# A change to a kernel

A Trainium2 kernel in Tile for eight cores. Each change is traced through the code before it is run; then its result is given, and at the end why.

## The inputs

From the reference program:

~~~python
kernel_name = 'mk_seq_postln_d1_jaxref_r2_9bd3cb'
~~~

The reference program's inputs, by name, type and shape, before any split over the cores:

~~~text
L0_attn_x: bfloat16 [4, 2048, 512]
L0_attn_band_importance: bfloat16 [1, 1024]
L0_attn_Wq: bfloat16 [512, 512]
L0_attn_bq: bfloat16 [512]
L0_attn_Wk: bfloat16 [512, 512]
L0_attn_bk: bfloat16 [512]
L0_attn_Wv: bfloat16 [512, 512]
L0_attn_bv: bfloat16 [512]
L0_attn_Wo: bfloat16 [512, 512]
L0_attn_bo: bfloat16 [512]
L0_attn_gamma: bfloat16 [512]
L0_attn_beta: bfloat16 [512]
L0_ffn_weight: bfloat16 [512, 512]
~~~

## The kernel

This version passes the check below.

~~~python
import numpy as np
from contextlib import ExitStack
from concourse import mybir
import concourse.bass as bass
BF = mybir.dt.bfloat16
F16 = mybir.dt.float16
I32 = mybir.dt.int32
F32 = mybir.dt.float32
ACT = mybir.ActivationFunctionType
OP = mybir.AluOpType
AX = mybir.AxisListType
ET = mybir.EngineType
D = 512
L = 2048
LB = 1024
HG = 4
KT = 16
QBS = [(0, 256), (256, 256), (512, 256), (768, 128), (896, 128)]
SCALE = 1.0 / float(np.sqrt(32.0))
EPS = 1e-5
RND = 192.0
RS = 1.0 / float(np.sqrt(512.0))
def input_shard_spec():
    return {"L0_attn_x": (("core_a", "core_b"), None, None)}
def _hadamard():
    h = np.array([[1.0]])
    while h.shape[0] < D:
        h = np.block([[h, h], [h, -h]])
    return h
class Jobs:
    STEP = 1810
    def __init__(self):
        self.items = []
        self.now = 0
        self.budget = 0
        self.done = set()
        self.dve = 0
        self.bank = 0
        self.holder = None
        self.spent = 0
    def add(self, name, gen, lane=None, cost=525, after=0):
        self.items.append([name, gen, after, lane, cost])
    def _step(self, item, used=0):
        item = self.holder or item
        try:
            pe, evac, *more = next(item[1])
        except StopIteration:
            self.done.add(item[0]); print("JOB", item[0], self.now/1000)
            self.items.remove(item)
            return 0
        self.spent += pe
        if evac is None:
            self.holder = item
            item[4] = pe
            return pe
        self.holder = None
        rest, item[4] = more
        self.dve = max(self.dve, self.now + used + pe) + evac
        if pe:
            self.bank = self.dve + 150
        self.dve += rest
        item[2] = self.dve + 150
        return pe
    def new_step(self, budget):
        self.budget = budget
    def pull(self):
        self.now += self.STEP / 2
        used = 0
        while True:
            lanes, pick, at = set(), None, self.now + used
            if self.holder:
                if self.holder[4] <= self.budget:
                    pick = self.holder
            elif self.dve - at <= 1200:
                for it in self.items:
                    if it[3] is not None and it[3] in lanes:
                        continue
                    if it[2] <= at and (not it[4] or self.bank <= at and it[4] <= self.budget):
                        pick = it
                        break
                    lanes.add(it[3])
            if pick is None:
                break
            pe = self._step(pick, used)
            used += pe
            self.budget -= pe
    def need(self, name):
        while name not in self.done:
            self._step(next(it for it in self.items if it[0] == name))
    def flush(self):
        while self.items:
            self._step(self.items[0])
def kernel(tc, ins, outs):
    nc = tc.nc
    x = ins["L0_attn_x"]
    out = outs[0][:, :, :].flatten_outer_dims().rearrange("(r i p) d -> i p r d", r=8, p=128)
    ident_d = nc.inline_tensor(np.eye(128).astype(mybir.dt.np(BF)), name="ident_c")
    had_d = nc.inline_tensor(_hadamard().astype(mybir.dt.np(F16)), name="hada_c")
    with ExitStack() as st:
        E = st.enter_context
        cst = E(tc.sbuf_pool(name="cst", bufs=1))
        pp = E(tc.sbuf_pool(name="pp", bufs=12))
        wk = E(tc.sbuf_pool(name="wk", bufs=1))
        sm = E(tc.sbuf_pool(name="sm", bufs=4))
        gt = E(tc.sbuf_pool(name="gt", bufs=2))
        S_ps = E(tc.psum_pool(name="S_ps", bufs=3))
        A_ps = E(tc.psum_pool(name="A_ps", bufs=1))
        X_ps = E(tc.psum_pool(name="X_ps", bufs=1))
        E(tc.manual_schedule(engines={ET.PE, ET.Activation, ET.DVE, ET.Pool, ET.SP}))
        V, A, G, T = nc.vector, nc.scalar, nc.gpsimd, nc.tensor
        ident = cst.tile([128, 128], BF, name="ident")
        xr = cst.tile([128, 8, D], BF, name="xr")
        wf = cst.tile([128, 4, D], BF, name="wf")
        mwork = gt.tile([128, 8, D], BF, name="every")
        bcol = cst.tile([128, 3, 4], BF, name="bcol")
        wT = {n: cst.tile([128, 4, D], BF, name="wT_" + n) for n in "kqvof"}
        xT = cst.tile([128, 4, L], BF, name="xT")
        wkey = {"k": "L0_attn_Wk", "q": "L0_attn_Wq", "v": "L0_attn_Wv", "o": "L0_attn_Wo"}
        half = nc.sync.partition_id() % 2
        start = [half * 1024, 1024 - half * 1024]
        def load_wT(n, a, b):
            nc.sync.dma_start_transpose(out=wT[n][:, :, a:b], in_=ins[wkey[n]][a:b, :])
        def load_xT(a, b):
            o, r = a // 1024, a % 1024
            nc.sync.dma_start_transpose(out=xT[:, :, a:b], in_=x[0, bass.ds(start[o] + r, b - a), :])
        nc.scalar.dma_start(out=ident[:], in_=ident_d[:, :])
        wkq = gt.tile([128, 8, D], BF, name="every")
        for i, n in enumerate("kqv"):
            nc.scalar.dma_start(out=wkq[:, i, :], in_=ins[wkey[n]][0:128, :])
        work = mwork[0:1, 0:3, :].rearrange("p a d -> p (a d)")
        nc.gpsimd.dma_start(out=work[:, 0:LB], in_=ins["L0_attn_band_importance"][:, :])
        for i, nm in enumerate(("L0_attn_bk", "L0_attn_bq", "L0_attn_bv")):
            nc.gpsimd.dma_start(out=bcol[:, i, :], in_=ins[nm][:].rearrange("(c p) -> p c", p=128))
        ident16 = cst.tile([128, 128], F16, name="ident16")
        load_xT(0, 256)
        load_xT(256, 512)
        load_xT(512, 1024)
        load_xT(1024, 1536)
        load_xT(1536, 2048)
        for n in "kqv":
            load_wT(n, 128, 512)
        load_wT("o", 0, 512)
        nc.sync.dma_start(out=wf[:], in_=ins["L0_ffn_weight"][:, :].rearrange("(c p) d -> p c d", p=128))
        nc.sync.dma_start(out=xr[:], in_=x[0, bass.ds(start[0], 1024), :].rearrange("(t p) d -> p t d", p=128))
        hada_t = cst.tile([128, 4, D], F16, name="hada_t")
        nc.sync.dma_start(out=hada_t[:], in_=had_d[:, :].rearrange("(c p) d -> p c d", p=128))
        bc = cst.tile([128, 3, D], BF, name="bc")
        gamma, beta, bo_b = bc[:, 0, :], bc[:, 1, :], bc[:, 2, :]
        for i, nm in enumerate(("L0_attn_gamma", "L0_attn_beta", "L0_attn_bo")):
            nc.sync.dma_start(out=bc[:, i, :], in_=ins[nm][:].rearrange("(a d) -> a d", a=1).broadcast_to([128, D]))
        kT = cst.tile([128, HG, L], BF, name="kT")
        qT = cst.tile([128, HG, 1024], BF, name="qT")
        v = cst.tile([128, KT, 16, 33], BF, name="v")
        mcol = cst.tile([128, KT], F32, name="mcol")
        one = cst.tile([1, 1], BF, name="one")
        G.memset(one[:], 1.0)
        G.tensor_copy(ident16[:], ident[:])
        bqk = cst.tile([128, 2, 4], F32, name="bqk")
        wide = [False]
        def side(dt):
            if wide[0]:
                t = S_ps.tile([128, 1024], F32, name="S")
                f = t[:, 0:512]
            else:
                t = X_ps.tile([128, 512], F32, name="side")
                f = t[:, :]
            return f if dt == F32 else f.bitcast(dt)
        def f_tr(oc):
            def g():
                ps = side(BF)
                for c in range(4):
                    T.transpose(ps[:, c * 128:(c + 1) * 128], wf[:, oc, c * 128:(c + 1) * 128], ident[:])
                V.tensor_copy(wT["f"][:, :, oc * 128:(oc + 1) * 128], ps[:, 0:512].rearrange("p (c k) -> p c k", c=4))
                yield 280, 330, 0, 0
            return g()
        def proj_job(n, hg, a, b, act=False):
            dst, bi = (kT, 0) if n == "k" else (qT, 1)
            def g():
                ps = side(F32)[:, 0:b - a]
                for c in range(4):
                    T.matmul(ps, lhsT=wT[n][:, c, hg * 128:(hg + 1) * 128], rhs=xT[:, c, a:b], start=c == 0, stop=c == 3)
                    if c == 1 and b - a == 512:
                        yield 525, None
                if act:
                    A.activation(dst[:, hg, a:b], ps, ACT.Identity, bias=bqk[:, bi, hg:hg + 1])
                else:
                    V.tensor_scalar(dst[:, hg, a:b], ps, bqk[:, bi, hg:hg + 1], None, op0=OP.add)
                yield b - a, 600, 0, 0
            return g()
        def v_job(hg, k4):
            def g():
                ps = side(F32)
                for i in range(4):
                    kt = k4 * 4 + i
                    for c in range(4):
                        T.matmul(ps[:, i * 128:(i + 1) * 128], lhsT=xT[:, c, kt * 128:(kt + 1) * 128], rhs=wT["v"][:, c, hg * 128:(hg + 1) * 128], start=c == 0, stop=c == 3)
                    if i == 1:
                        yield 550, None
                V.tensor_tensor(v[:, k4 * 4:(k4 + 1) * 4, hg * 4:(hg + 1) * 4, 0:32], ps.rearrange("p (i h d) -> p i h d", i=4, h=4),
                                mcol[:, k4 * 4:(k4 + 1) * 4].unsqueeze(2).unsqueeze(3).broadcast_to([128, 4, 4, 32]), op=OP.mult)
                yield 550, 600, 0, 0
            return g()
        keep = mwork[0:1, 5:7, :].rearrange("p a d -> p (a d)")
        def mask_top():
            top = cst.tile([1, 8], BF, name="top8")
            G.memset(work[:, LB:LB + 8], 3.0e38)
            V.max(out=top[:], in_=work[:, 0:LB])
            V.memset(top[:, 3:8], 3.0e38)
            V.match_replace(out=work[:, 0:LB + 8], in_to_replace=top[:], in_values=work[:, 0:LB + 8], imm_value=-3.3e38)
            V.tensor_scalar(keep, work[:, 0:LB], -3.2e38, None, op0=OP.is_gt)
        def mask_job():
            ps = side(F32)
            for kt in range(8):
                T.matmul(ps[:, kt:kt + 1], lhsT=keep[:, kt * 128:(kt + 1) * 128], rhs=one[:], start=True, stop=True)
            mnat = cst.tile([128, 24], F32, name="mnat")
            V.memset(mnat[:], 1.0)
            V.tensor_copy(mnat[:, 0:8], ps[:, 0:8])
            V.tensor_copy(mnat[:, 16:24], ps[:, 0:8])
            hv = V.partition_id() % 2
            V.tensor_copy(mcol[:], mnat[:, bass.ds(hv * 8, 16)])
            G.tensor_copy(v[:, :, :, 32], mcol[:].unsqueeze(2).broadcast_to([128, KT, 16]))
            yield 560, 600, 300, 0
        J = Jobs()
        wide[0] = True
        junk = cst.tile([128, 512], BF, name="junk")
        V.memset(junk[:], 0.0)
        jexp = sm.tile([128, 1], F32, name="jexp")
        A.activation(jexp[:], junk[:, 0:1], ACT.Exp)
        acc = [A_ps.tile([128, 512], F32, name="acc")]
        def warm(n):
            for _ in range(n):
                T.matmul(acc[0][:, 264:512], lhsT=ident[:], rhs=junk[:, 0:248], start=True, stop=True, skip_group_check=True)
        def w_first(i, n):
            ps = side(BF)
            for c in range(4):
                T.transpose(ps[:, c * 128:(c + 1) * 128], wkq[:, i, c * 128:(c + 1) * 128], ident[:])
            A.copy(wT[n][:, :, 0:128], ps[:, 0:512].rearrange("p (c k) -> p c k", c=4))
        for _ in range(5):
            T.matmul(acc[0][:], lhsT=junk[:, 0:128], rhs=junk[:], start=True, stop=True)
        w_first(0, "k")
        w_first(1, "q")
        warm(4)
        G.tensor_copy(bqk[:], bcol[:, 0:2, :])
        mask_top()
        for g in (proj_job("k", 0, 0, 256, True), proj_job("q", 0, 0, 256, True)):
            for _ in g:
                pass
        w_first(2, "v")
        warm(2)
        J.add("k0a", proj_job("k", 0, 256, 512))
        J.done.add("k00")
        J.add("mask", mask_job())
        J.add("v00", v_job(0, 0))
        J.add("k01", proj_job("k", 0, 512, 1024))
        J.add("v01", v_job(0, 1))
        J.add("k02", proj_job("k", 0, 1024, 1536))
        J.add("v02", v_job(0, 2))
        J.add("k03", proj_job("k", 0, 1536, 2048))
        J.add("v03", v_job(0, 3))
        J.add("q0b", proj_job("q", 0, 256, 512))
        J.add("q0c", proj_job("q", 0, 512, 1024))
        for hg in range(1, 4):
            J.add("k%d0" % hg, proj_job("k", hg, 0, 512))
            J.add("q%da" % hg, proj_job("q", hg, 0, 512))
            J.add("v%d0" % hg, v_job(hg, 0))
            for i in range(1, 4):
                J.add("k%d%d" % (hg, i), proj_job("k", hg, i * 512, (i + 1) * 512))
                J.add("v%d%d" % (hg, i), v_job(hg, i))
            J.add("q%dc" % hg, proj_job("q", hg, 512, 1024))
        cb = cst.tile([128, D], F32, name="cb")
        def o_job():
            bvr = wk.tile([128, 4, 128], BF, name="cT0")
            G.tensor_copy(bvr[:], bcol[:, 2, :].unsqueeze(2).broadcast_to([128, 4, 128]))
            ps = side(F32)
            for c in range(4):
                T.matmul(ps, lhsT=bvr[:, c, :], rhs=wT["o"][:, c, :], start=c == 0, stop=c == 3)
            V.tensor_tensor(cb[:], ps, bo_b, op=OP.add)
            yield 1050, 600, 0, 0
        def f_job():
            for oc in range(4):
                wq = wf
                s = sm.tile([128, 4], F32, name="fs")
                V.tensor_reduce(s[:, 0:1], wq[:, oc, :], axis=AX.X, op=OP.add, apply_absolute_value=True)
                V.tensor_scalar(s[:, 1:2], s[:, 0:1], 1.0 / D, 1e-5, op0=OP.mult, op1=OP.max)
                V.tensor_scalar(s[:, 2:3], s[:, 1:2], 0.5, None, op0=OP.mult)
                V.tensor_scalar(s[:, 3:4], s[:, 1:2], -0.5, None, op0=OP.mult)
                a = wk.tile([128, D], BF, name="qq0")
                b = wk.tile([128, D], BF, name="qq1")
                V.tensor_scalar(a[:], wq[:, oc, :], s[:, 2:3], s[:, 1:2], op0=OP.is_gt, op1=OP.mult)
                V.tensor_scalar(b[:], wq[:, oc, :], s[:, 3:4], s[:, 1:2], op0=OP.is_lt, op1=OP.mult)
                V.tensor_tensor(wq[:, oc, :], a[:], b[:], op=OP.subtract)
                yield 0, 0, 2400, 280
                yield from f_tr(oc)
        J.add("o", o_job(), cost=800, after=45000)
        J.add("f", f_job(), cost=0, after=45000)
        ctx = {}
        tail = [False]
        def rstd(mv):
            r = sm.tile([128, 4], F32, name="rstd")
            V.tensor_scalar(r[:, 0:1], mv[:, 1:2], EPS, None, op0=OP.add)
            V.tensor_scalar(r[:, 1:2], mv[:, 1:2], EPS, -0.5, op0=OP.add, op1=OP.mult)
            V.tensor_scalar(r[:, 2:3].bitcast(I32), r[:, 0:1].bitcast(I32), -0.5, float(0x5F3759DF), op0=OP.mult, op1=OP.add)
            for _ in range(2):
                V.scalar_tensor_tensor(r[:, 3:4], r[:, 2:3], r[:, 1:2], r[:, 2:3], op0=OP.mult, op1=OP.mult)
                V.scalar_tensor_tensor(r[:, 2:3], r[:, 3:4], 1.5, r[:, 2:3], op0=OP.add, op1=OP.mult)
            return r[:, 2:3]
        def stats(src, nm):
            s6 = sm.tile([128, 6], F32, name="s6")
            mv = sm.tile([128, 2], F32, name=nm)
            V.bn_stats(out=s6[:], in_=src)
            V.bn_aggr(out=mv[:], in_=s6[:])
            return mv
        def post_job(t, cx, off):
            i = t % 3
            def w(shape, dt, nm):
                return wk.tile(shape, dt, name=nm + str(i))
            xb, xc = w([128, D], F32, "xb"), w([128, D], F32, "xc")
            G.tensor_tensor(xc[:], xr[:, t, :], cb[:], op=OP.add)
            G.tensor_tensor(xb[:], xr[:, t, :], beta, op=OP.add)
            ps = side(BF)
            for c in range(4):
                T.transpose(ps[:, c * 128:(c + 1) * 128], cx[:, off, c * 128:(c + 1) * 128], ident[:])
            cT = w([128, 4, 128], BF, "cT")
            V.tensor_copy(cT[:], ps[:, 0:512].rearrange("p (c k) -> p c k", c=4))
            yield 280, 330, 0, 525
            ps = side(F32)
            for c in range(4):
                T.matmul(ps, lhsT=cT[:, c, :], rhs=wT["o"][:, c, :], start=c == 0, stop=c == 3)
                if c == 1:
                    yield 525, None
            y = w([128, D], F32, "y")
            V.tensor_tensor(y[:], ps, xc[:], op=OP.add)
            mv1 = stats(y[:], "mv1")
            r1 = rstd(mv1)
            yield 525, 600, 2000, 0
            V.scalar_tensor_tensor(y[:], y[:], mv1[:, 0:1], gamma, op0=OP.subtract, op1=OP.mult)
            z = w([128, D], F32, "z")
            V.scalar_tensor_tensor(z[:], y[:], r1, xb[:], op0=OP.mult, op1=OP.add)
            mv2 = stats(z[:], "mv2")
            yield 0, 0, 2100, 0
            r2 = rstd(mv2)
            x1 = w([128, D], F16, "x1")
            V.tensor_scalar(x1[:], z[:], mv2[:, 0:1], r2, op0=OP.subtract, op1=OP.mult)
            yield 0, 0, 1700, 280
            ps = side(F16)
            for c in range(4):
                T.transpose(ps[:, c * 128:(c + 1) * 128], x1[:, c * 128:(c + 1) * 128], ident16[:])
            zT = w([128, 4, 128], F16, "zT")
            V.tensor_copy(zT[:], ps[:, 0:512].rearrange("p (c k) -> p c k", c=4))
            yield 280, 330, 0, 525
            f = sm.tile([128, 4], F32, name="f4")
            ps = side(F32)
            for c in range(4):
                T.matmul(ps, lhsT=zT[:, c, :], rhs=hada_t[:, c, :], start=c == 0, stop=c == 3)
                if c == 1:
                    yield 525, None
            V.tensor_reduce(f[:, 0:1], ps, axis=AX.X, op=OP.max, apply_absolute_value=True)
            V.tensor_scalar(f[:, 1:2], f[:, 0:1], RS, 1e-5, op0=OP.mult, op1=OP.max)
            V.reciprocal(f[:, 2:3], f[:, 1:2])
            V.tensor_scalar(f[:, 2:3], f[:, 2:3], 7.0 * RS, None, op0=OP.mult)
            qq = w([128, D], BF, "qq")
            V.tensor_scalar(qq[:], ps, f[:, 2:3], RND, op0=OP.mult, op1=OP.add)
            V.tensor_scalar(f[:, 3:4], f[:, 1:2], 1.0 / 7.0, None, op0=OP.mult)
            yield 525, 1900, 100, 280
            ps = side(BF)
            for c in range(4):
                T.transpose(ps[:, c * 128:(c + 1) * 128], qq[:, c * 128:(c + 1) * 128], ident[:])
            qTt = w([128, 4, 128], BF, "qTt")
            V.tensor_scalar(qTt[:], ps[:, 0:512].rearrange("p (c k) -> p c k", c=4), RND, 7.0, op0=OP.subtract, op1=OP.min)
            yield 280, 450, 0, 525
            ps = side(F32)
            for c in range(4):
                T.matmul(ps, lhsT=qTt[:, c, :], rhs=wT["f"][:, c, :], start=c == 0, stop=c == 3)
                if c == 1:
                    yield 525, None
            V.scalar_tensor_tensor(y[:], ps, f[:, 3:4], x1[:], op0=OP.mult, op1=OP.add)
            mv3 = stats(y[:], "mv3")
            yield 525, 600, 800, 0
            r3 = rstd(mv3)
            o = w([128, D], BF, "o")
            (V if tail[0] else G).tensor_scalar(o[:], y[:], mv3[:, 0:1], r3, op0=OP.subtract, op1=OP.mult)
            yield 0, 0, 1200, 0
            every = gt.tile([128, 8, D], BF, name="every")
            with tc.collective(replica_groups=[list(range(8))], shared_outs=[every[:]], sems=1) as cc:
                (recv,) = cc.sems
                cc.remote_dma_broadcast_einops(every[:], o[:], remote_sem=recv, repeat="R p f -> S p R f")
                cc.wait_inc(recv, 16, acquire=[every[:]])
            nc.sync.dma_start(out=out[t], in_=every[:])
            yield 0, 0, 0, 0
        order = [(hg, qb) for hg in (0, 1) for qb in (0, 1, 2)] + [(2, 0), (2, 1), (3, 0), (3, 1), (2, 2), (3, 2)] + [(hg, qb) for qb in (3, 4) for hg in range(4)]
        steps = []
        for hg, qb in order:
            nk = 512 // QBS[qb][1]
            for k0 in range(0, KT, nk):
                steps.append((hg, qb, k0, nk))
        P = {}
        def qk(s):
            hg, qb, k0, nk = steps[s]
            q0, qn = QBS[qb]
            if hg == 0 and qb == 0 and k0 < 4:
                if k0 == 2:
                    J.need("k0a")
            else:
                J.need("k%d%d" % (hg, (k0 + nk - 1) // 4))
            if (hg, qb) != (0, 0):
                J.need("q%d%s" % (hg, ("b" if hg == 0 else "a") if q0 + qn <= 512 else "c"))
            Sx = [S_ps.tile([128, 1024], F32, name="S") for _ in range(2)]
            for k in range(nk):
                kt = k0 + k
                for h in range(4):
                    T.matmul(Sx[h // 2][:, (h % 2) * 512 + k * qn:(h % 2) * 512 + (k + 1) * qn], lhsT=kT[32 * h:32 * h + 32, hg, kt * 128:(kt + 1) * 128],
                             rhs=qT[32 * h:32 * h + 32, hg, q0:q0 + qn], start=True, stop=True, tile_position=(32 * h, 0))
            for hh in range(2):
                p = pp.tile([128, 1024], BF, name="p")
                A.activation(p[:], Sx[hh][:], ACT.Exp, scale=SCALE)
                P[s, hh] = p
        def av(s):
            hg, qb, k0, nk = steps[s]
            q0, qn = QBS[qb]
            if k0 == 0 and s:
                acc[0] = A_ps.tile([128, 512], F32, name="acc")
            nq = qn // 128
            a = acc[0][:, 0:nq * 132].rearrange("p (t h d) -> p t h d", t=nq, h=4)
            J.need("v%d%d" % (hg, k0 // 4))
            for k in range(nk):
                kt = k0 + k
                for h in range(4):
                    for t in range(nq):
                        o = (h % 2) * 512 + k * qn + t * 128
                        T.matmul(a[:, t, h, :], lhsT=P[s, h // 2][:, o:o + 128], rhs=v[:, kt, hg * 4 + h, :],
                                 start=kt == 0 and t == 0 and h == 0, stop=kt == KT - 1, skip_group_check=True)
            if k0 + nk < KT and s >= 8:
                lack = 350 - J.spent
                J.spent = 0
                while lack > 0:
                    T.matmul(acc[0][:, 264:512], lhsT=ident[:], rhs=junk[:, 0:248], start=False, stop=True, skip_group_check=True)
                    lack -= 130
            if k0 + nk == KT:
                if hg == 0:
                    ctx[qb] = wk.tile([128, nq, D], BF, name="ctx%d" % qb)
                rc = sm.tile([128, 2, 4], F32, name="rc")
                V.reciprocal(rc[:, 0:nq, :], a[:, :, :, 32])
                V.tensor_tensor(ctx[qb][:, :, hg * 128:(hg + 1) * 128].rearrange("p t (h d) -> p t h d", h=4), a[:, :, :, 0:32],
                                rc[:, 0:nq, :].unsqueeze(3).broadcast_to([128, nq, 4, 32]), op=OP.mult)
                J.dve = max(J.dve, J.now) + 500
                if hg == 3:
                    for t in range(nq):
                        tt = q0 // 128 + t
                        J.add("post%d" % tt, post_job(tt, ctx[qb], t), lane="post%d" % (tt % 3), cost=280)
        N = len(steps)
        nav = 0
        resume = 0
        def lag(s):
            return max(1, 6 - s // 3) if s < 18 else 1
        first = {0: ("k0a", "mask"), 1: ("v00", "k01"), 2: ("v01",), 3: ("k02",), 4: ("v02",), 5: ("k03",), 6: ("v03",)}
        qk(0)
        for n in first.pop(0):
            J.need(n)
        for s in range(N):
            if s == 6:
                wide[0] = False
            if s + 1 < N:
                qk(s + 1)
            for n in first.pop(s + 1, ()):
                J.need(n)
            if s >= 7:
                J.new_step(850)
                J.pull()
            k = 0
            while nav + lag(s) <= s + 1 and k < 2 and s >= resume:
                av(nav)
                if steps[nav][2] + steps[nav][3] == KT:
                    resume = s + 2
                if k:
                    J.budget -= 400
                nav += 1
                k += 1
            if s >= 7:
                J.pull()
        while nav < N:
            av(nav)
            nav += 1
        wide[0] = True
        tail[0] = True
        J.flush()
~~~

## The check

Each version is built for the chip and then run in the instruction-level simulator with its race detector on. The run must end, and the outputs must be finite and agree with the reference within bounds. A version can fail by a data race, a semaphore race, a deadlock, NaN or inf, wrong values, a read of memory that it has not written, or a refusal by the build. The simulator fills memory that was never written with NaN and refuses most reads of bytes that still belong to an earlier tile. Tile gives a tile its slot at its first write; tiles of one tag take their slots in the order in which the code first writes them, while other ready work may be reordered; a deadlock over slots is found when the kernel is built.

## Change 1, to the kernel above

~~~diff
--- before.py
+++ after.py
@@ -32,58 +32,50 @@
     def __init__(self):
         self.items = []
         self.now = 0
-        self.budget = 0
+        self.cur = 0
         self.done = set()
         self.dve = 0
         self.bank = 0
-        self.holder = None
         self.spent = 0
-    def add(self, name, gen, lane=None, cost=525, after=0):
+    def add(self, name, gen, lane=None, cost=1050, after=0):
         self.items.append([name, gen, after, lane, cost])
-    def _step(self, item, used=0):
-        item = self.holder or item
+    def _step(self, item):
         try:
-            pe, evac, *more = next(item[1])
+            pe, evac, rest, item[4] = next(item[1])
         except StopIteration:
             self.done.add(item[0]); print("JOB", item[0], self.now/1000)
             self.items.remove(item)
-            return 0
+            return
         self.spent += pe
-        if evac is None:
-            self.holder = item
-            item[4] = pe
-            return pe
-        self.holder = None
-        rest, item[4] = more
-        self.dve = max(self.dve, self.now + used + pe) + evac
+        self.cur += pe
+        self.dve = max(self.dve, self.cur + 100) + evac
         if pe:
             self.bank = self.dve + 150
         self.dve += rest
         item[2] = self.dve + 150
-        return pe
-    def new_step(self, budget):
-        self.budget = budget
-    def pull(self):
-        self.now += self.STEP / 2
-        used = 0
+    def begin(self, taken):
+        self.now += self.STEP
+        self.cur = self.now + taken
+    def fill(self, limit):
+        end = self.now + limit
         while True:
-            lanes, pick, at = set(), None, self.now + used
-            if self.holder:
-                if self.holder[4] <= self.budget:
-                    pick = self.holder
-            elif self.dve - at <= 1200:
-                for it in self.items:
-                    if it[3] is not None and it[3] in lanes:
-                        continue
-                    if it[2] <= at and (not it[4] or self.bank <= at and it[4] <= self.budget):
-                        pick = it
+            lanes, pick, at = set(), None, end
+            for it in self.items:
+                if it[3] is not None and it[3] in lanes:
+                    continue
+                lanes.add(it[3])
+                if not it[4]:
+                    if it[2] <= end and self.dve - self.cur <= 1000:
+                        pick, at = it, self.cur
                         break
-                    lanes.add(it[3])
+                    continue
+                t = max(self.cur, it[2], self.bank)
+                if t + it[4] <= end and t < at and self.dve - t - it[4] <= 800:
+                    pick, at = it, t
             if pick is None:
                 break
-            pe = self._step(pick, used)
-            used += pe
-            self.budget -= pe
+            self.cur = at
+            self._step(pick)
     def need(self, name):
         while name not in self.done:
             self._step(next(it for it in self.items if it[0] == name))
@@ -179,13 +171,11 @@
                 ps = side(F32)[:, 0:b - a]
                 for c in range(4):
                     T.matmul(ps, lhsT=wT[n][:, c, hg * 128:(hg + 1) * 128], rhs=xT[:, c, a:b], start=c == 0, stop=c == 3)
-                    if c == 1 and b - a == 512:
-                        yield 525, None
                 if act:
                     A.activation(dst[:, hg, a:b], ps, ACT.Identity, bias=bqk[:, bi, hg:hg + 1])
                 else:
                     V.tensor_scalar(dst[:, hg, a:b], ps, bqk[:, bi, hg:hg + 1], None, op0=OP.add)
-                yield b - a, 600, 0, 0
+                yield 2 * (b - a), 600, 0, 0
             return g()
         def v_job(hg, k4):
             def g():
@@ -194,11 +184,9 @@
                     kt = k4 * 4 + i
                     for c in range(4):
                         T.matmul(ps[:, i * 128:(i + 1) * 128], lhsT=xT[:, c, kt * 128:(kt + 1) * 128], rhs=wT["v"][:, c, hg * 128:(hg + 1) * 128], start=c == 0, stop=c == 3)
-                    if i == 1:
-                        yield 550, None
                 V.tensor_tensor(v[:, k4 * 4:(k4 + 1) * 4, hg * 4:(hg + 1) * 4, 0:32], ps.rearrange("p (i h d) -> p i h d", i=4, h=4),
                                 mcol[:, k4 * 4:(k4 + 1) * 4].unsqueeze(2).unsqueeze(3).broadcast_to([128, 4, 4, 32]), op=OP.mult)
-                yield 550, 600, 0, 0
+                yield 1100, 600, 0, 0
             return g()
         keep = mwork[0:1, 5:7, :].rearrange("p a d -> p (a d)")
         def mask_top():
@@ -259,14 +247,6 @@
         J.add("v03", v_job(0, 3))
         J.add("q0b", proj_job("q", 0, 256, 512))
         J.add("q0c", proj_job("q", 0, 512, 1024))
-        for hg in range(1, 4):
-            J.add("k%d0" % hg, proj_job("k", hg, 0, 512))
-            J.add("q%da" % hg, proj_job("q", hg, 0, 512))
-            J.add("v%d0" % hg, v_job(hg, 0))
-            for i in range(1, 4):
-                J.add("k%d%d" % (hg, i), proj_job("k", hg, i * 512, (i + 1) * 512))
-                J.add("v%d%d" % (hg, i), v_job(hg, i))
-            J.add("q%dc" % hg, proj_job("q", hg, 512, 1024))
         cb = cst.tile([128, D], F32, name="cb")
         def o_job():
             bvr = wk.tile([128, 4, 128], BF, name="cT0")
@@ -291,8 +271,17 @@
                 V.tensor_tensor(wq[:, oc, :], a[:], b[:], op=OP.subtract)
                 yield 0, 0, 2400, 280
                 yield from f_tr(oc)
-        J.add("o", o_job(), cost=800, after=45000)
-        J.add("f", f_job(), cost=0, after=45000)
+        for hg in range(1, 4):
+            J.add("k%d0" % hg, proj_job("k", hg, 0, 512))
+            J.add("q%da" % hg, proj_job("q", hg, 0, 512))
+            J.add("v%d0" % hg, v_job(hg, 0))
+            for i in range(1, 4):
+                J.add("k%d%d" % (hg, i), proj_job("k", hg, i * 512, (i + 1) * 512))
+                J.add("v%d%d" % (hg, i), v_job(hg, i))
+            J.add("q%dc" % hg, proj_job("q", hg, 512, 1024))
+            if hg == 2:
+                J.add("o", o_job())
+                J.add("f", f_job(), cost=0, after=45000)
         ctx = {}
         tail = [False]
         def rstd(mv):
@@ -322,17 +311,15 @@
                 T.transpose(ps[:, c * 128:(c + 1) * 128], cx[:, off, c * 128:(c + 1) * 128], ident[:])
             cT = w([128, 4, 128], BF, "cT")
             V.tensor_copy(cT[:], ps[:, 0:512].rearrange("p (c k) -> p c k", c=4))
-            yield 280, 330, 0, 525
+            yield 280, 330, 0, 1050
             ps = side(F32)
             for c in range(4):
                 T.matmul(ps, lhsT=cT[:, c, :], rhs=wT["o"][:, c, :], start=c == 0, stop=c == 3)
-                if c == 1:
-                    yield 525, None
             y = w([128, D], F32, "y")
             V.tensor_tensor(y[:], ps, xc[:], op=OP.add)
             mv1 = stats(y[:], "mv1")
             r1 = rstd(mv1)
-            yield 525, 600, 2000, 0
+            yield 1050, 600, 2000, 0
             V.scalar_tensor_tensor(y[:], y[:], mv1[:, 0:1], gamma, op0=OP.subtract, op1=OP.mult)
             z = w([128, D], F32, "z")
             V.scalar_tensor_tensor(z[:], y[:], r1, xb[:], op0=OP.mult, op1=OP.add)
@@ -347,13 +334,11 @@
                 T.transpose(ps[:, c * 128:(c + 1) * 128], x1[:, c * 128:(c + 1) * 128], ident16[:])
             zT = w([128, 4, 128], F16, "zT")
             V.tensor_copy(zT[:], ps[:, 0:512].rearrange("p (c k) -> p c k", c=4))
-            yield 280, 330, 0, 525
+            yield 280, 330, 0, 1050
             f = sm.tile([128, 4], F32, name="f4")
             ps = side(F32)
             for c in range(4):
                 T.matmul(ps, lhsT=zT[:, c, :], rhs=hada_t[:, c, :], start=c == 0, stop=c == 3)
-                if c == 1:
-                    yield 525, None
             V.tensor_reduce(f[:, 0:1], ps, axis=AX.X, op=OP.max, apply_absolute_value=True)
             V.tensor_scalar(f[:, 1:2], f[:, 0:1], RS, 1e-5, op0=OP.mult, op1=OP.max)
             V.reciprocal(f[:, 2:3], f[:, 1:2])
@@ -361,21 +346,19 @@
             qq = w([128, D], BF, "qq")
             V.tensor_scalar(qq[:], ps, f[:, 2:3], RND, op0=OP.mult, op1=OP.add)
             V.tensor_scalar(f[:, 3:4], f[:, 1:2], 1.0 / 7.0, None, op0=OP.mult)
-            yield 525, 1900, 100, 280
+            yield 1050, 1900, 100, 280
             ps = side(BF)
             for c in range(4):
                 T.transpose(ps[:, c * 128:(c + 1) * 128], qq[:, c * 128:(c + 1) * 128], ident[:])
             qTt = w([128, 4, 128], BF, "qTt")
             V.tensor_scalar(qTt[:], ps[:, 0:512].rearrange("p (c k) -> p c k", c=4), RND, 7.0, op0=OP.subtract, op1=OP.min)
-            yield 280, 450, 0, 525
+            yield 280, 450, 0, 1050
             ps = side(F32)
             for c in range(4):
                 T.matmul(ps, lhsT=qTt[:, c, :], rhs=wT["f"][:, c, :], start=c == 0, stop=c == 3)
-                if c == 1:
-                    yield 525, None
             V.scalar_tensor_tensor(y[:], ps, f[:, 3:4], x1[:], op0=OP.mult, op1=OP.add)
             mv3 = stats(y[:], "mv3")
-            yield 525, 600, 800, 0
+            yield 1050, 600, 800, 0
             r3 = rstd(mv3)
             o = w([128, D], BF, "o")
             (V if tail[0] else G).tensor_scalar(o[:], y[:], mv3[:, 0:1], r3, op0=OP.subtract, op1=OP.mult)
@@ -429,12 +412,6 @@
                         o = (h % 2) * 512 + k * qn + t * 128
                         T.matmul(a[:, t, h, :], lhsT=P[s, h // 2][:, o:o + 128], rhs=v[:, kt, hg * 4 + h, :],
                                  start=kt == 0 and t == 0 and h == 0, stop=kt == KT - 1, skip_group_check=True)
-            if k0 + nk < KT and s >= 8:
-                lack = 350 - J.spent
-                J.spent = 0
-                while lack > 0:
-                    T.matmul(acc[0][:, 264:512], lhsT=ident[:], rhs=junk[:, 0:248], start=False, stop=True, skip_group_check=True)
-                    lack -= 130
             if k0 + nk == KT:
                 if hg == 0:
                     ctx[qb] = wk.tile([128, nq, D], BF, name="ctx%d" % qb)
@@ -444,14 +421,21 @@
                                 rc[:, 0:nq, :].unsqueeze(3).broadcast_to([128, nq, 4, 32]), op=OP.mult)
                 J.dve = max(J.dve, J.now) + 500
                 if hg == 3:
+                    J.need("o")
+                    J.need("f")
                     for t in range(nq):
                         tt = q0 // 128 + t
                         J.add("post%d" % tt, post_job(tt, ctx[qb], t), lane="post%d" % (tt % 3), cost=280)
+        def warm_keep(s):
+            lack = 700 - J.spent
+            J.spent = 0
+            if steps[s][2] + steps[s][3] < KT:
+                while lack > 0 and J.cur < J.now + 1600:
+                    T.matmul(acc[0][:, 264:512], lhsT=ident[:], rhs=junk[:, 0:248], start=False, stop=True, skip_group_check=True)
+                    lack -= 130
+                    J.cur += 130
         N = len(steps)
         nav = 0
-        resume = 0
-        def lag(s):
-            return max(1, 6 - s // 3) if s < 18 else 1
         first = {0: ("k0a", "mask"), 1: ("v00", "k01"), 2: ("v01",), 3: ("k02",), 4: ("v02",), 5: ("k03",), 6: ("v03",)}
         qk(0)
         for n in first.pop(0):
@@ -463,20 +447,31 @@
                 qk(s + 1)
             for n in first.pop(s + 1, ()):
                 J.need(n)
-            if s >= 7:
-                J.new_step(850)
-                J.pull()
+            J.begin(500)
             k = 0
-            while nav + lag(s) <= s + 1 and k < 2 and s >= resume:
-                av(nav)
-                if steps[nav][2] + steps[nav][3] == KT:
-                    resume = s + 2
-                if k:
-                    J.budget -= 400
-                nav += 1
-                k += 1
-            if s >= 7:
-                J.pull()
+            if s < 8:
+                while nav + 6 - s // 3 <= s + 1 and k < 2:
+                    av(nav)
+                    nav += 1
+                    k += 1
+                J.bank = J.dve = J.cur
+            elif s % 2 == 0:
+                if nav <= s - 5:
+                    av(nav)
+                    nav += 1
+                    J.cur += 420
+                J.fill(1750)
+            else:
+                m = 3 if nav < s - 3 else 2
+                while nav <= s - 2 and k < m:
+                    if k == m - 1:
+                        J.fill(1700 - 420)
+                    av(nav)
+                    nav += 1
+                    k += 1
+                    J.cur += 420
+                warm_keep(nav - 1)
+                J.fill(1750)
         while nav < N:
             av(nav)
             nav += 1
~~~

### Trace

1. The hunks, in order.
- `Jobs`: `holder`, `budget`, `new_step`, `pull` become `cur`, `begin`, `fill`; this is host-side emission order only.
- `proj_job`, `v_job`: the mid-job `yield ..., None` is dropped. They touch the PSUM tags `side` or `S`.
- Job list: the hg 1..3 loop moves below `o_job` and `f_job`; "o" and "f" are added at hg == 2, and "o" loses `after=45000`. Touches `cb`, `cT0`, `qq0`, `qq1`, `wT["f"]`.
- `post_job`: three mid-yields go and the costs change.
- `av`: the filler matmuls leave; `J.need("o")` and `J.need("f")` enter before posts are added; `warm_keep` is new and writes `acc[0][:, 264:512]`.
- Main loop: `lag` and `resume` go; there is a new even/odd schedule for `av`, which decides the `p` slots (12) and the single `acc` slot.

2. Do the Python names still hold? `_step` runs `pe, evac, rest, item[4] = next(item[1])`, so every yield needs four values. Two-value yields stood in `proj_job`, `v_job` and three places of `post_job`; all five are deleted. `mask_job` yields `560, 600, 300, 0`, `o_job` `1050, 600, 0, 0`, `f_tr` `280, 330, 0, 0`. `J.budget` and `J.pull` have no remaining user. `o_job` and `f_job` are defined above the loop that adds them. This closes.

3. Can `need` miss a name? `next(it for it in ...)` raises if a name is neither in `items` nor done. `qk` asks for `k00` (put in `done` by hand), `k0a`, `k01`..`k33`, `q0b`, `q0c`, `q1a`..`q3c`; `av` asks for `v00`..`v33`, "o", "f". All are added before `qk(0)`. Jobs emitted early by `fill` are entered in `done` on StopIteration, or remain in `items` until then. This closes.

4. Does `fill` terminate? Each pick advances one generator or removes an item, and generators are finite. With no pick the loop breaks.

5. The `p` slots: `pp` has 12 buffers and each `qk` writes two, so six steps outstanding when `qk(s+1)` is emitted fill the pool. ACT follows written order, so a seventh would wait on an `av` emitted later on PE. By hand, where the condition is `nav + 6 - s // 3 <= s + 1`:
- s=0..3: no `av`; after `qk(4)` steps 0..4 are outstanding.
- s=4: `qk(5)` makes 0..5, six steps, 12 tiles; then 0+5<=5 gives `av(0)`.
- s=5: `qk(6)` makes 1..6, six; `av(1)`.
- s=6: `qk(7)` makes 2..7, six; 2+4<=7 and 3+4<=7 give `av(2)`, `av(3)`.
- s=7: `qk(8)` makes 4..8, five; `av(4)`, nav=5.
- s=8, even: `qk(9)` makes 5..9; `nav <= 3` is false.
- s=9, odd: `qk(10)` makes 5..10, six, exactly full; 5 < 6 gives m=3: `av(5)`, `av(6)`, `av(7)`, nav=8.
- s=10: 8..11, four. s=11: 8..12, five; 8 < 8 is false, m=2, nav=10.
From there nav equals s-3 at each odd s and the peak is five steps. N is 48 + 48 + 32 = 128; at s=127 `av(124)` and `av(125)` run, and the tail loop does 126 and 127. The peak is 12 of 12, never 13. This closes, exactly full at s=4, 5, 6 and 9.

6. Does any `av` run ahead of its `qk`? At odd s the bound is `nav <= s - 2`, while `qk(s+1)` has been emitted. At s=6 `av(3)` is well behind. `P[s, h // 2]` always exists.

7. The `acc` slot, with `resume` gone: may the next block start in the same trip as the last of the old? At s=9 `av(7)` ends block (0,0); `av(8)` at s=11 makes a new tile. Its first matmul waits for `V.reciprocal` and the `V.tensor_tensor` of the old tile, both emitted inside `av(7)`. Their inputs are earlier PE work, so PE only stalls. Even if a trip held both, the emission order would be the same. This closes.

8. `warm_keep(nav - 1)`: does it write a bank that DVE is reading, or corrupt sums? It runs only if `steps[s][2] + steps[s][3] < KT`, so the current tile's block is still open and its readers are not emitted. `start=False` clears no bits; the PSUM page of the Trainium skill says that such a matmul overwrites where the bit is clear and adds where it is set. The block's first matmul has `start=True` and cleared the bank's bits; accumulating sums occupy columns 0..263 at most (nq=2), and the filler occupies 264..511 with `junk` zero. At s=9, nav-1=7 ends a block, so there is no filler; at s=11, nav-1=9 follows the start of step 8. Nothing reads those columns. This closes.

9. The undivided jobs: does removing the holder leave two users of the one `side` buffer? Each step writes `ps` and evacuates it before its yield, so the X_ps tile has no reader emitted after the next tile's writer. During `flush`, `wide` is True and tiles come from `S`, equally self-contained. This closes.

10. Is "o" too early without `after=45000`? It reads `wT["o"]`, `bo_b` and `bcol`, all written by DMAs issued in the preamble; Tile puts the waits in. `cT0` is shared with posts of i=0, but a post is added only after `J.need("o")`. The reads of `cb` in post stage one come after its write by that line. `qq0`, `qq1` and `wT["f"]` are covered by `J.need("f")`, even where `f` was only half done.

11. Post lanes: `lanes.add(it[3])` runs for the first item of each lane, so post t finishes before post t+3 touches the `wk` tags of the same i. In `sm` (4 buffers), `mv1`, `mv2`, `mv3` and `f4` have at most three live holders. `rstd` is the suspect: r1 is kept from one stage to the next while other lanes allocate r2 and r3. At most three r1 are kept and the others are finished in their own stage, so a fourth slot is free from the pool. The zero-cost branch also picks a ready normalisation stage ahead of costed work. `flush` runs posts in list order, ascending. The suspicion closes on free-pool allocation.

12. The collective: `every` (two buffers) is written, awaited and stored inside one step, and emission does not depend on the core, so all cores broadcast in the same order. `out[t]` is indexed by t, so a changed finishing order moves no data.

13. Weighing: no new operand, space or arithmetic appears; what changes is order. The riskiest place is the `p` pool, full at `qk(10)`, and it closes because `av(4)` at s=7 leaves nav=5. The second is the filler in `acc`, closed by the `< KT` test. A pass is forecast, with the remaining doubt in slot order among the interleaved posts.

Verdict before the run: it passes the check (chance of passing: 90 in 100).

### Result

The version passed the check.

## Why change 1 passed

A near version deadlocked:

~~~text
concourse.bass_interp.DeadlockException: Deadlock detected!
Tile cT0_3006 (needed by I-3007, InstTensorCopy from kernel.py::261) is waiting for a slot of tag 'cT0' (without tag= or offset=, a tile's tag is its name) of pool 'wk' (bufs=1); all of that tag's slots are held by cT0_2990.
If the tiles on a line above must be live at the same time, raise bufs= for their tag or give some of them another tag.
Core 0, ins I-3009, InstMatmult from kernel.py::264 deadlocked waiting for instruction I-3007, InstTensorCopy from kernel.py::261 to complete in instruction I-3009
[cut]
~~~

From that version to this one:

~~~diff
--- before.py
+++ after.py
@@ -248,12 +248,4 @@
         J.add("q0b", proj_job("q", 0, 256, 512))
         J.add("q0c", proj_job("q", 0, 512, 1024))
-        for hg in range(1, 4):
-            J.add("k%d0" % hg, proj_job("k", hg, 0, 512))
-            J.add("q%da" % hg, proj_job("q", hg, 0, 512))
-            J.add("v%d0" % hg, v_job(hg, 0))
-            for i in range(1, 4):
-                J.add("k%d%d" % (hg, i), proj_job("k", hg, i * 512, (i + 1) * 512))
-                J.add("v%d%d" % (hg, i), v_job(hg, i))
-            J.add("q%dc" % hg, proj_job("q", hg, 512, 1024))
         cb = cst.tile([128, D], F32, name="cb")
         def o_job():
@@ -280,6 +272,15 @@
                 yield 0, 0, 2400, 280
                 yield from f_tr(oc)
-        J.add("o", o_job(), cost=800, after=45000)
-        J.add("f", f_job(), cost=0, after=45000)
+        for hg in range(1, 4):
+            J.add("k%d0" % hg, proj_job("k", hg, 0, 512))
+            J.add("q%da" % hg, proj_job("q", hg, 0, 512))
+            J.add("v%d0" % hg, v_job(hg, 0))
+            for i in range(1, 4):
+                J.add("k%d%d" % (hg, i), proj_job("k", hg, i * 512, (i + 1) * 512))
+                J.add("v%d%d" % (hg, i), v_job(hg, i))
+            J.add("q%dc" % hg, proj_job("q", hg, 512, 1024))
+            if hg == 2:
+                J.add("o", o_job())
+                J.add("f", f_job(), cost=0, after=45000)
         ctx = {}
         tail = [False]
@@ -421,4 +422,6 @@
                 J.dve = max(J.dve, J.now) + 500
                 if hg == 3:
+                    J.need("o")
+                    J.need("f")
                     for t in range(nq):
                         tt = q0 // 128 + t
~~~

The tag `cT0` in pool `wk` (bufs=1) has two users: `o_job` writes `bvr` under `name="cT0"`, and `post_job` for t with `t % 3 == 0` writes its `cT` there. `bvr` is safe only if it does not come inside a post tile's use of that tag, between the write of that tile and its last read.

In the passing version `av` runs `J.need("o")` and `J.need("f")` under `if hg == 3:` before any `J.add("post%d" ...)`. So `o_job` has written `bvr`, read it in its four matmuls and written `cb` before a post exists, and every post's `xc` reads a finished `cb`.

The near version lacks those two lines and keeps "o" behind `after=45000`, after the hg 1..3 jobs. No `need` asks for it before posts start. Its message says that `cT0_3006`, needed by an `InstTensorCopy`, waits for the slot held by `cT0_2990`, and an `InstMatmult` waits for that copy. The message gives lines, not jobs, but the header `@@ -248,12 +248,4 @@` makes `def o_job():` line 259 of the near version, so line 261 is the copy into `bvr` and line 264 is `o_job`'s matmul: `cT0_3006` is `bvr`. The only other writer of the tag is `post_job`, so `cT0_2990` is a post's `cT`. Its reads stand in that post's next step, emitted later on the in-order PE queue, behind `o_job`'s matmuls.

The deciding rule, one slot per buffer of a tag, comes from the message.

On a chip. No chip run of this version is shown, and a pass in the simulator leaves that open.

The trace in hindsight. The forecast was right. Step 10 decided it: it saw that "`cT0` is shared with posts of i=0, but a post is added only after `J.need("o")`", the line the near version lacks. Step 13 ranked the `p` pool as riskiest; step 5's count of 12 tiles at `qk(5)`, `qk(6)`, `qk(7)` and `qk(10)` recounts correctly. Step 11's `sm` closing rests on its count of at most three kept `r1` against four slots, and on a slot being taken from whichever are free; the pass agrees with it for this build. Step 9's and step 8's closings recount.

To carry over. When jobs emitted in a computed order share a tag in a bufs=1 pool, find the line that forces one job to finish before the other's first tile is written; here it is `J.need("o")` before the posts are added.
